# A change to a kernel

A Trainium2 kernel in raw Bass. Each change is traced through the code before it is run; then its result is given, and at the end why.

## The inputs

From the reference program:

~~~python
kernel_name = 'mk_prb_d2_jaxref_r8_4e878e'
~~~

The reference program's inputs, by name, type and shape:

~~~text
L0_attn_x: float32 [16, 512, 128]
L0_attn_W_DQ: float32 [64, 8]
L0_attn_W_UQ: float32 [8, 64]
L0_attn_W_DKV: float32 [128, 8]
L0_attn_W_UKV: float32 [16, 128]
L0_attn_W_QR: float32 [64, 8]
L0_attn_W_KR: float32 [64, 8]
L0_attn_W_O: float32 [8, 8]
L0_attn_q_norm_w: float32 [8]
L0_attn_k_norm_w: float32 [8]
L0_ffn_W_r: float32 [128, 128]
L0_ffn_W_k: float32 [128, 128]
L0_ffn_W_v: float32 [128, 128]
L0_ffn_mu_r: float32 [128]
L0_ffn_mu_k: float32 [128]
L1_attn_w_qkv: float32 [128, 384]
L1_attn_w_proj: float32 [128, 128]
L1_attn_b_proj: float32 [128]
L1_ffn_fc1_A: float32 [32, 128, 64]
L1_ffn_fc1_B: float32 [32, 64, 512]
L1_ffn_fc2_A: float32 [32, 512, 64]
L1_ffn_fc2_B: float32 [32, 64, 128]
L1_ffn_fc1_logits: float32 [32]
L1_ffn_fc2_logits: float32 [32]
~~~

## The kernel

This version passes the check below. Parts that the changes do not touch are left out, as marked.

~~~python
import collections
import math
from contextlib import ExitStack
from itertools import zip_longest
import numpy as np
import concourse.bass as bass
from concourse import mybir
F32 = mybir.dt.float32
BF16 = mybir.dt.bfloat16
I32 = mybir.dt.int32
U16 = mybir.dt.uint16
ALU = mybir.AluOpType
ACT = mybir.ActivationFunctionType
AX_X = mybir.AxisListType.X
P = 128
NB, T, D = 16, 512, 128
H, HD = 16, 8
NT = T // P
G = 4
NG = H // G
FF = 512
NF = FF // P
PRIM, RANK = 32, 64
NC = PRIM * RANK // P
VW, PAIR = 32, 2
NPAIR = NG // PAIR
ACC = VW // PAIR
SCALE = float(HD) ** -0.5
LN_EPS = 1e-5
RMS_EPS = 1.1920929e-07
NEG = -1e30
TWO_MINUS_ONES = -(1.0 + 0xBF80 / 2.0 ** 23)
PHI = (1.0 + math.sqrt(5.0)) / 2.0
GELU_C, GELU_K = 0.7978845608028654, 0.044715
Q_PARTS = (0, 0, 1, 0, 1, 2)
K_PARTS = (0, 1, 0, 2, 1, 0)
TERMS = len(Q_PARTS)
BROW = 48
BIAS_ROWS = 4 * 3
MROW = BROW + BIAS_ROWS
KROWS = MROW + 2
E, HALF = 2, P // 2
STACK_DMAS = 2 * E * TERMS
MROW_DMAS = 2
FIRST, LAST = -2, NB
COMPOSE_FROM = 24
BOTH = 3
ST_BANKS, MAX_BANKS = 3, 4
PACKS = {
    0: (((0, 0),), ((2, 0), (2, 2)), ((0, 1),), ((1, 0), (3, 0)), ((0, 2),), ((1, 1), (3, 1)), ((0, 3),),
        ((2, 1), (2, 3)), ((1, 2), (3, 2)), ((1, 3), (3, 3))),
    1: tuple(((kt, j),) for kt in range(NT) for j in (1, 0, 3, 2)),
}
TILES = [[(p, pack, tile) for p, pack in enumerate(PACKS[layer]) for tile in pack] for layer in range(2)]
PACK_ROWS = len(PACKS[0])
EXPS = [len(PACKS[layer]) for layer in range(2)]
def beside_tiles(layer):
    seen, order = collections.Counter(), []
    for _, _, (kt, j) in TILES[layer]:
        e, qt = 1 - j % E, NT - 1 - kt
        order.append((e + E * seen[e, qt], qt))
        seen[e, qt] += 1
    return order
BESIDE = [beside_tiles(layer) for layer in range(2)]
def max_blocks(i):
    _, pack, tile = TILES[0][i]
    qt = BESIDE[0][i][1]
    if qt == 1:
        column, diagonal = 2 * P * pack.index(tile), (P, 3 * P)
    elif qt == NT - 1:
        column, diagonal = 0, (3 * P,)
    else:
        column, diagonal = (0 if qt == 2 else 3 * P), (2 * P, 3 * P)
    return column, (diagonal if tile == pack[-1] else None)
def max_column(j, qt):
    return 2 * NT * (j % E) + NT * (j // E) + qt
def place(layer, kt, j):
    if layer == 1:
        return G * kt + j, 0, T
    width = T - P * kt
    row, column = {0: (j, 0), 1: (G + j, 0), 3: (G + j, T - P), 2: (2 * G + j % 2, 2 * P * (j // 2))}[kt]
    return row, column, width
WORK_USES = {
    0: {"MT0": (2, 0, 0), "FR": (6, 0, 1), "FK": (9, 0, 1), "XT": (14, 0, 2), "FV": (15, 0, 1),
        "OA": (16, 0, -1), "MT1": (19, 0, 0), "PJ0": (22, 0, 2), "PJ1": (24, 0, 2), "PJ2": (27, 0, 2),
        "PJ3": (31, 0, 2), "MT2": (32, 0, 0), "FT": (35, 0, 1), "QT": (47, 1, 2), "OB": (49, 0, 0),
        "MT3": (54, 0, 1), "KT": (59, 1, 2)},
    1: {"H0": (3, 0, 1), "MT0": (4, 0, 0), "H1": (9, 0, 1), "H2": (15, 0, 1), "MT1": (17, 0, 0),
        "OA": (19, 0, -1), "XT": (21, 0, 2), "AT": (25, 0, -1), "H3": (28, 0, 1), "PR": (30, 0, -1),
        "VP": (33, 0, 1), "MT2": (35, 0, 0), "QT": (42, 1, 2), "KT": (44, 2, 2), "OB": (48, 0, 0),
        "Y0": (53, 0, 1), "Y1": (57, 0, 1), "MT3": (59, 0, 1), "Y2": (61, 0, 1), "Y3": (62, 0, 1)},
}
BY_DVE = ("OA", "OB", "FV", "QT", "KT", "PR")
OTHER_WORK = {
    0: {"MIX": (2, 1), "LN": (3, 2), "NORM": (7, 2), "VALUES": (15, 1), "POST": (21, -1),
        "STORE": (26, -1), "SQUARE": (32, 2), "MEAN": (35, 2), "ROOT": (38, 2), "SCALE_QK": (43, 2)},
    1: {"LN": (3, 2), "NORM": (18, 2), "BESIDE": (22, -1), "STORE": (34, -1)},
}
def bf16_parts(x):
    parts, left = [], np.asarray(x, np.float64)
    for _ in range(3):
        bits = left.astype(np.float32).view(np.uint32)
        bits = ((bits + 0x7FFF + ((bits >> 16) & 1)) >> 16).astype(np.uint32)
        parts.append(bits.astype(np.uint16))
        left = left - (bits << 16).view(np.float32).astype(np.float64)
    return parts
# ... lines 107 to 113 left out
    def sign_bits(x):
        return np.where(x > 0, 0x3F80, np.where(x < 0, 0xBF80, 0)).astype(np.uint16)
# ... lines 116 to 125 left out
    def __init__(self, layer, number, i=None):
        self.layer, self.number, self.i = layer, number, i
    def has(self, off):
        return 0 <= self.number + off < NB
    def parity(self, off):
        return (self.number + off) % 2
    def due(self, name, slot):
        at = {**WORK_USES[self.layer], **OTHER_WORK[self.layer]}[name]
        return at[0] == slot and self.has(at[-1])
    def out(self, name, slot, more=0):
        at, later, off = WORK_USES[self.layer][name]
        return at + later + more == slot and self.has(off)
    def after(self, name, slot, later):
        at, off = OTHER_WORK[self.layer][name]
        return at + later == slot and self.has(off)
    def count(self, per, extra=0, off=0):
        fixed = per * (self.number + off) + extra
        return fixed if self.i is None else self.i * (2 * per) + fixed
    def packs(self, layer, u, number, off=0):
        return EXPS[layer] * (NG * (self.number + off) + u) + number
    def use(self, key):
        return USES[self.layer, self.number, key]
Use = collections.namedtuple("Use", "ring bank before full taken")
def slots_in_order():
    for n in range(FIRST, LAST + 1 - BOTH):
        yield from ((Body(0, n), slot) for slot in range(NG * NT * G))
    for n in range(BOTH):
        for slot in range(NG * NT * G):
            yield Body(0, LAST + 1 - BOTH + n), slot
            yield Body(1, FIRST + n), slot
    for n in range(FIRST + BOTH, LAST + 1):
        yield from ((Body(1, n), slot) for slot in range(NG * NT * G))
# ... lines 158 to 160 left out
    def add(key, ring, layer, semaphore, full=None):
        counts[layer, semaphore] += 1
        at = len(rings[ring])
        before = rings[ring][at - banks[ring]] if at >= banks[ring] else None
        taken = (layer, semaphore, counts[layer, semaphore])
        rings[ring].append(taken)
        uses[key] = Use(ring, at % banks[ring], before, full, taken[1:])
    for body, slot in slots_in_order():
        layer, u, i = body.layer, slot // (NT * G), slot % (NT * G)
# ... lines 170 to 182 left out
USES = ring_uses()
def run(body):
    for _ in body:
        pass
def run_first_layer(eng, body):
    for n in range(FIRST + 2, LAST + 1 - BOTH):
        run(body(Body(0, n)))
def run_both_layers(body):
    for n in range(BOTH):
        for _ in zip_longest(body(Body(0, LAST + 1 - BOTH + n)), body(Body(1, FIRST + n))):
            pass
def run_second_layer(eng, body):
    for n in range(FIRST + BOTH, LAST + 1):
        run(body(Body(1, n)))
def wait(eng, sem, value):
    if not isinstance(value, int) or value > 0:
        eng.wait_ge(sem, value)
def wait_apart(eng, sem, value, passed):
    if not isinstance(value, int):
        eng.wait_ge(sem, value)
        eng.sem_inc(passed, 1)
    elif value > 0:
        eng.wait_ge(sem, value)
def build(nc, a, out):
    x_in = a["L0_attn_x"]
    x1_dram = nc.dram_tensor("x1_between_layers", (NB, T, D), F32).ap()
    parts_dram = nc.dram_tensor("parts_scratch", (2, 3, P, T), BF16).ap()
    x_src = {0: x_in, 1: x1_dram}
    x_dst = {0: x1_dram.rearrange("b t d -> (b t) d"), 1: out.rearrange("b t d -> (b t) d")}
# ... lines 212 to 217 left out
    with ExitStack() as ctx:
        def sb(name, shape, dt=F32):
            return ctx.enter_context(nc.sbuf_tensor(name, shape, dt))
        def sem(name):
            return ctx.enter_context(nc.semaphore(name))
        s1 = ctx.enter_context(nc.psum_tensor("scores_for_max", [P, MAX_BANKS, T], F32))
        st = ctx.enter_context(nc.psum_tensor("scores_transposed", [P, ST_BANKS, T], F32))
        acc = ctx.enter_context(nc.psum_tensor("pv_acc", [P, T], F32))
# ... lines 226 to 234 left out
        x_tile = sb("x_tile", [P, NT, D])
        xn = sb("xn", [P, NT, D])
        x_res = sb("x_res", [P, NT, D])
        x_new = sb("x_new", [P, NT, D])
# ... lines 239 to 241 left out
        ffn = sb("ffn", [P, 2, NT, D])
        rest = sb("rest", [P, 2, T])
        fa = sb("fa", [P, T])
        fb = sb("fb", [P, T])
        fc = sb("fc", [P, T])
        fd = sb("fd", [P, T])
        stats = sb("stats", [P, NT, 6])
        mv = sb("mv", [P, NT, 2])
        rstd = sb("rstd", [P, NT])
        sqr = sb("sqr", [P, NT, 2 * P])
        ssq = sb("ssq", [P, NT * 32])
        rrms = sb("rrms", [P, NT * 32])
        maxs = sb("maxs", [P, 2, G * NT])
        msp = sb("msp", [P, 2, G * NT], BF16)
        mT = sb("mT", [2 * G * NT, P], BF16)
        rsum = sb("rsum", [P, NT * G * PAIR])
        half = sb("minus_half", [P, NT * 32])
        ident = sb("ident", [P, P])
# ... lines 260 to 263 left out
        blocks = sb("blocks", [P, P])
        near_bias = sb("near_bias", [P, NT, P])
        slots_now = sb("slots_now", [P, 2, NT], I32)
        a_batch = sb("a_batch", [P, NT], I32)
        wcat = sb("wcat", [P, 4, P])
        wrkv = sb("wrkv", [P, 3, P])
        mu = sb("mu", [P, 4])
        normw = sb("normw", [P, 2, HD])
        wqkv = sb("wqkv", [P, 3 * P])
        wproj = sb("wproj", [P, P])
        bproj = sb("bproj", [P, P])
        w1 = sb("w1", [P, FF])
        w2 = sb("w2", [P, NF, D])
# ... lines 277 to 291 left out
        rep_chain = sem("rep_chain")
        passed = sem("passed")
        ready = sem("ready")
        S = []
        for layer in range(2):
# ... lines 297 to 307 left out
        ENGINES = 5
        SETUP_LOADS, LATER_LOADS = 18, 10
        def border(eng, n):
            eng.drain().then_inc(ready, 1)
            eng.wait_ge(ready, ENGINES * n)
# ... lines 313 to 316 left out
        def load_for_compose(eng, n):
            stage, name = compose_loads[n]
            eng.dma_start(stage.rearrange("p (c n) -> p c n", c=NC),
                          a[name].rearrange("(c p) n -> p c n", p=P)).then_inc(compose_in[n], 16)
# ... lines 321 to 360 left out
                def load_bias(side, p):
                    for e in range(E):
                        row = HALF * e + BROW
                        sp.dma_start((qs, ks)[side][p][row:row + BIAS_ROWS, :, :].bitcast(U16),
                                     bias_dram[side].unsqueeze(1).broadcast_to([BIAS_ROWS, H // E, T])
                                     ).then_inc(bias_in, 16)
                def load_x(of, batch):
                    if of == 1:
                        sp.wait_ge(S[0]["xn_done"], NT * NB)
                        sp.wait_ge(S[0]["x_stored"], 16 * NT * (batch + 1))
                    wait(sp, S[of]["xn_done"], NT * batch)
                    sp.dma_start(x_tile[:], x_src[of][batch].rearrange("(t p) f -> p t f", p=P)
                                 ).then_inc(S[of]["x_loaded"], 16)
# ... lines 374 to 429 left out
        def _(pe):
# ... lines 431 to 442 left out
            def compose_first(slot):
                c = (slot - COMPOSE_FROM) // 2
                if slot < COMPOSE_FROM or slot % 2 or c >= NC:
                    return
                if c == 0:
                    pe.wait_ge(setup_dve, 6)
                    pe.wait_ge(compose_in[1], 16)
                last = mm(acc[:], stage_a1[:, P * c:P * c + P], stage_b1[:, FF * c:FF * c + FF],
                          start=(c == 0), stop=(c == NC - 1))
                if c == NC - 1:
                    last.then_inc(setup_pe, 1)
            def compose_second(slot):
                f, c = slot // NC, slot % NC
                if slot == 0:
                    pe.wait_ge(setup_dve, 7)
                    pe.wait_ge(stage_free, 1)
                    pe.wait_ge(compose_in[2], 16)
                last = mm(acc[:, P * f:P * f + P], stage_a2[:, FF * c + P * f:FF * c + P * f + P],
                          stage_b2[:, P * c:P * c + P], start=(c == 0), stop=(c == NC - 1))
                if slot == NF * NC - 1:
                    last.then_inc(setup_pe, 1)
            def body(B):
                s, layer = S[B.layer], B.layer
                def claim(key):
                    use = B.use(key) if isinstance(key, str) else key
                    if use.before:
                        layer_, semaphore, count = use.before
                        pe.wait_ge(S[layer_][semaphore], count)
                    return (st, s1)[use.ring][:, use.bank, :]
                def taken_out(name):
                    pe.wait_ge(s[B.use(name).taken[0]], B.use(name).taken[1])
# ... lines 474 to 542 left out
                def other(slot):
                    u, full = slot // 16, s["work_full"]
                    mo, mu_ = (u + 1) // NG, (u + 1) % NG
                    for name, oo, pair in (("OA", -1, 1), ("OB", 0, 0)):
                        if B.due(name, slot):
                            work = claim(name)
                            pe.wait_ge(s["acc_taken"], B.count(NPAIR, pair + 1, oo))
                            for qt in range(NT):
                                last = tr(work[:, P * qt:P * qt + P], accS[:, P * qt:P * qt + P], ident[:])
                            last.then_inc(full, 1)
                    if B.due(f"MT{u}", slot):
                        work = claim(f"MT{u}")
                        pe.wait_ge(s["msplit"], B.count(2 * NG, 2 * mu_ + 2, mo))
                        tr(work[0:2 * G * NT, 0:P // 2].bitcast(BF16), msp[:].rearrange("p a b -> p (a b)"),
                           identb[:]).then_inc(full, 1)
                    if B.due("XT", slot):
                        work = claim("XT")
                        pe.wait_ge(s["xn_done"], B.count(NT, NT, 2))
                        for t in range(NT):
                            last = tr(work[:, P * t:P * t + P], xn[:, t, :], ident[:])
                        last.then_inc(full, 1)
                    if layer == 0:
                        for n, name in enumerate(("FR", "FK")):
                            if B.due(name, slot):
                                work = claim(name)
                                pe.wait_ge(s["mix_done"], B.count(4, 2 * n + 2, 1))
                                mm(work, wrkv[:, n, :], (fa, fb)[n][:], start=True, stop=True).then_inc(full, 1)
                        if B.due("FV", slot):
                            work = claim("FV")
                            pe.wait_ge(s["kact_done"], B.count(1, 1, 1))
                            mm(work, wrkv[:, 2, :], fd[:], start=True, stop=True).then_inc(full, 1)
                        for t in range(NT):
                            if B.due(f"PJ{t}", slot):
                                work = claim(f"PJ{t}")
                                if t == 0:
                                    taken_out("XT")
                                mm(work, xnT[:, B.parity(2), 1 + P * t:1 + P * t + P],
                                   wcat[:].rearrange("p a n -> p (a n)"), start=True, stop=True).then_inc(full, 1)
                        if B.due("FT", slot):
                            work = claim("FT")
                            taken_out("FV")
                            for t in range(NT):
                                last = tr(work[:, P * t:P * t + P], fa[:, P * t:P * t + P], ident[:])
                            last.then_inc(full, 1)
                        for side, name in enumerate(("QT", "KT")):
                            if B.due(name, slot):
                                work = claim(name)
                                if side == 0:
                                    pe.wait_ge(s["rms"], B.count(4, 4, 2))
                                else:
                                    pe.wait_ge(s["k_done"], B.count(2, 2, 2))
                                for t in range(NT):
                                    last = tr(work[:, P * t:P * t + P], big[:, t, P * side:P * side + P], ident[:])
                                last.then_inc(full, 1)
                    else:
                        for f in range(NF):
                            if B.due(f"H{f}", slot):
                                work = claim(f"H{f}")
                                mm(work, w1[:, P * f:P * f + P], xnT[:, B.parity(1), 1:T + 1],
                                   start=True, stop=True).then_inc(full, 1)
                        if B.due("AT", slot):
                            work = claim("AT")
# ... lines 605 to 663 left out
        def _(act):
# ... lines 665 to 671 left out
            def body(B):
                s, layer = S[B.layer], B.layer
                full, taken = s["work_full"], s["act_taken"]
                def filled(name):
                    act.wait_ge(full, B.use(name).full)
                    return (st, s1)[B.use(name).ring][:, B.use(name).bank, :]
                def other(slot):
                    u = slot // 16
                    mo, mu_ = (u + 1) // NG, (u + 1) % NG
                    if B.out(f"MT{u}", slot):
                        work = filled(f"MT{u}")
                        if layer == 1 and B.number == FIRST + 1:
                            act.wait_ge(S[0]["mrow_loaded"], NG * 16 * MROW_DMAS * NB)
                        wait(act, s["mrow_loaded"], B.count(NG * 16 * MROW_DMAS, 16 * MROW_DMAS * mu_, mo))
                        fn(mT[:], work[0:2 * G * NT, 0:P // 2].bitcast(BF16), ACT.Copy).then_inc(taken, 1)
                    if B.out("XT", slot):
                        work = filled("XT")
                        fn(xnT[:, B.parity(2), 1:T + 1], work, ACT.Copy).then_inc(taken, 1)
                    for side, name in enumerate(("QT", "KT")):
                        if B.due(name, slot):
                            first_part(side)
                        if B.out(name, slot, 1):
                            second_part(side)
                    if layer == 0:
                        if B.out("FR", slot):
                            work = filled("FR")
                            fn(fc[:], work, ACT.Tanh, scale=0.5).then_inc(taken, 1)
                        if B.out("FK", slot):
                            work = filled("FK")
                            fn(fd[:], work, ACT.Relu).then_inc(taken, 1)
                        for t in range(NT):
                            if B.out(f"PJ{t}", slot):
                                work = filled(f"PJ{t}")
                                if t == 0:
                                    wait(act, s["vals_done"], B.count(1, 0, 2))
                                fn(big[:, t, :], work, ACT.Copy).then_inc(taken, 1)
                        if B.due("VALUES", slot):
                            wait(act, s["pv_done"], B.count(NG * NT, 0))
                            fn(vals[:, B.parity(1), :, :, 0:HD],
                               big[:, :, 3 * P:4 * P].rearrange("p t (h d) -> p t h d", h=H), ACT.Copy
                               ).then_inc(s["vals_done"], 1)
                        if B.out("FT", slot):
                            work = filled("FT")
                            if B.has(-1):
                                act.wait_ge(s["post"], B.count(2, 2, -1))
                            fn(ffn[:, B.parity(1)].rearrange("p t d -> p (t d)"), work, ACT.Copy, scale=0.5
                               ).then_inc(taken, 1)
                        if B.due("SQUARE", slot):
                            act.wait_ge(taken, B.use("PJ3").taken[1])
                            fn(sqr[:], big[:, :, 0:2 * P], ACT.Square).then_inc(s["sq_done"], 1)
                        if B.due("ROOT", slot):
                            act.wait_ge(s["rms"], B.count(4, 3, 2))
                            fn(rrms[:], ssq[:], ACT.Sqrt).then_inc(s["root_done"], 1)
                    else:
                        for f in range(NF):
                            if B.out(f"H{f}", slot):
                                work = filled(f"H{f}")
                                wait(act, s["hidden_done"], B.count(NF, f, 1))
                                fn(fd[:], work, ACT.Copy)
                                fn(fa[:], work, ACT.Square, scale=GELU_K ** 0.5).then_inc(taken, 1)
                            if B.out(f"H{f}", slot, 3):
                                act.wait_ge(s["gelu"], B.count(NF, f + 1, 1))
                                fn(fc[:], fb[:], ACT.Tanh, scale=GELU_C).then_inc(s["tanh_done"], 1)
                        if B.out("AT", slot):
                            work = filled("AT")
                            fn(attT[:], work, ACT.Copy).then_inc(taken, 1)
                        if B.out("VP", slot):
                            work = filled("VP")
# ... lines 740 to 752 left out
                def first_part(side):
                    work = filled(("QT", "KT")[side])
                    if layer == 1 and B.number == FIRST:
                        act.wait_ge(S[0]["parts_stored"], 32 * NB)
                    wait(act, s["parts_stored"], B.count(32, 0, 2))
                    fn(parts[:, side, 0, :], work, ACT.Copy).then_inc(s["part0_done"], 1)
                def second_part(side):
                    act.wait_ge(s["dve_taken"], B.use(("QT", "KT")[side]).taken[1])
                    fn(parts[:, side, 1, :], rest[:, side], ACT.Copy).then_inc(s["part1_done"], 1)
# ... lines 762 to 796 left out
        def _(dve):
            v = nc.vector
            def weigh(l):
                dve.wait_ge(compose_in[3 * l], 16)
                rows = (stage_a1, stage_b2)[l].rearrange("p (c n) -> p c n", c=NC)
                v.tensor_tensor(rows, rows, lcol[:, l, :].unsqueeze(2).broadcast_to([P, NC, P]),
                                ALU.mult).then_inc(setup_dve, 1)
            def set_up():
# ... lines 805 to 826 left out
                for l in range(2):
                    for two, rows in enumerate((slice(0, 64), slice(64, P))):
                        own = lall[rows, l, :].rearrange("p (c two) -> p two c", two=2)[:, two, :]
                        last = v.tensor_scalar(lcol[rows, l, :], own, lst[rows, l, 3:4], None, ALU.mult)
                last.then_inc(rep_chain, 1)
                dve.wait_ge(rep_chain, 3)
                dve.wait_ge(setup_pe, 2)
                v.tensor_tensor(wcat[:], s1[:, 0, :].rearrange("p (a n) -> p a n", a=4),
                                blocks[:].unsqueeze(1).broadcast_to([P, 4, P]), ALU.mult)
                v.tensor_tensor(normw[:, 1, :], normw[:, 0, :], normw[:, 1, :], ALU.mult).then_inc(rep_chain, 1)
                dve.wait_ge(rep_chain, 4)
                other_map = wcat[:, 2, :].rearrange("p (h d) -> p h d", h=H)
                v.tensor_tensor(other_map, other_map, normw[:, 0, :].unsqueeze(1).broadcast_to([P, H, HD]), ALU.mult)
                v.memset(xnT[:, :, 0:1], 0.0).then_inc(setup_dve, 1)
                weigh(0)
            def before_second_body():
                weigh(1)
                dve.wait_ge(setup_pe, 3)
                v.tensor_copy(w1[:], acc[:]).then_inc(stage_free, 1)
                dve.wait_ge(later_in, 16 * LATER_LOADS)
                v.tensor_scalar(mu[:, 2:4], mu[:, 0:2], -1.0, 1.0, ALU.mult, ALU.add).then_inc(rep_chain, 1)
                dve.wait_ge(rep_chain, 5)
            def after_second_body():
                dve.wait_ge(setup_pe, 4)
                v.tensor_scalar(w2[:].rearrange("p f d -> p (f d)"), acc[:], 0.5, None, ALU.mult
                                ).then_inc(stage_free, 1)
                v.memset(vals[:, 1], 0.0).then_inc(rep_chain, 1)
                dve.wait_ge(rep_chain, 6)
                v.memset(vals[:, 1, :, :, HD:HD + 1].rearrange("p t h d -> p (t h) d"), 1.0
                         ).then_inc(stage_free, 1)
            def body(B):
                s, layer = S[B.layer], B.layer
                full, taken = s["work_full"], s["dve_taken"]
                def filled(name):
                    dve.wait_ge(full, B.use(name).full)
                    return (st, s1)[B.use(name).ring][:, B.use(name).bank, :]
                def link(op, name, per, n, off):
                    op.then_inc(s[name], 1)
                    dve.wait_ge(s[name], B.count(per, n, off))
                def other(slot):
                    u = slot // 16
                    for name, oo, pair in (("OA", -1, 1), ("OB", 0, 0)):
                        if B.out(name, slot):
                            work = filled(name)
                            heads = work.rearrange("p (x c) -> p x c", c=ACC)
                            if B.has(-1):
                                before = Body(layer, B.number - 1).use("OB") if name == "OA" else B.use("OA")
                                dve.wait_ge(taken, before.taken[1])
                            link(v.reciprocal(rsum[:], heads[:, :, HD]), "rec", NPAIR, pair + 1, oo)
                            if pair == 0 and layer == 0 and B.has(oo - 1):
                                dve.wait_ge(s["post"], B.count(2, 2, oo - 1))
                            if pair == 0 and layer == 1 and B.number + oo == 0:
                                dve.wait_ge(S[0]["post"], 2 * NB)
                            for n in range(PAIR):
                                first = G * HD * (PAIR * pair + n)
                                last = v.tensor_tensor(
# ... lines 883 to 885 left out
                                    .unsqueeze(3).broadcast_to([P, NT, G, HD]), ALU.mult)
                            last.then_inc(taken, 1)
                    if B.due("LN", slot):
                        dve.wait_ge(s["x_loaded"], B.count(16, 16, 2))
                        for t in range(NT):
                            last = v.bn_stats(stats[:, t, :], x_tile[:, t, :])
                        last.then_inc(s["ln"], 1)
                        wait_apart(dve, s["ln"], B.count(3, 1, 2), passed)
                        for t in range(NT):
                            last = v.bn_aggr(mv[:, t, :], stats[:, t, :])
                        link(last, "ln", 3, 2, 2)
                        v.tensor_scalar(mv[:, :, 1], mv[:, :, 1], LN_EPS, None, ALU.add).then_inc(s["ln"], 1)
                    if B.due("NORM", slot):
                        dve.wait_ge(s["pow_ln"], B.count(1, 1, 2))
                        for t in range(NT):
                            v.tensor_scalar(xn[:, t, :], x_tile[:, t, :], mv[:, t, 0:1], rstd[:, t:t + 1],
                                            ALU.subtract, ALU.mult).then_inc(s["xn_done"], 1)
                    for side, name in enumerate(("QT", "KT")):
                        if B.out(name, slot):
                            leave_rest(side)
                    if layer == 0:
                        if B.due("MIX", slot):
                            xt = xnT[:, B.parity(1), :]
                            for n, mix in enumerate((fa, fb)):
                                link(v.tensor_scalar(mix[:], xt[:, 1:T + 1], mu[:, n:n + 1], None, ALU.mult),
                                     "mix_done", 4, 2 * n + 1, 1)
                                v.scalar_tensor_tensor(out=mix[:], in0=xt[:, 0:T], scalar=mu[:, 2 + n:3 + n],
                                                       in1=mix[:], op0=ALU.mult, op1=ALU.add
                                                       ).then_inc(s["mix_done"], 1)
                        if B.out("FV", slot):
                            work = filled("FV")
                            v.scalar_tensor_tensor(out=fa[:], in0=fc[:], scalar=1.0, in1=work,
                                                   op0=ALU.add, op1=ALU.mult).then_inc(taken, 1)
                        if B.due("MEAN", slot):
                            dve.wait_ge(s["sq_done"], B.count(1, 1, 2))
                            link(v.reduce_sum(ssq[:].rearrange("p (t x) -> p t x", t=NT),
                                              sqr[:].rearrange("p t (x d) -> p t x d", d=HD), AX_X),
                                 "rms", 4, 1, 2)
# ... lines 924 to 946 left out
                def leave_rest(side):
                    work = filled(("QT", "KT")[side])
                    if layer == 1 and B.number == FIRST:
                        dve.wait_ge(S[0]["part2_done"], 2 * NB)
                    dve.wait_ge(s["part0_done"], B.count(2, side + 1, 2))
                    v.tensor_tensor(rest[:, side], work, parts[:, side, 0, :], ALU.subtract).then_inc(taken, 1)
                def gelu_inner(f):
                    dve.wait_ge(s["act_taken"], B.use(f"H{f}").taken[1])
                    v.scalar_tensor_tensor(out=fb[:], in0=fa[:], scalar=1.0, in1=fd[:], op0=ALU.add,
                                           op1=ALU.mult).then_inc(s["gelu"], 1)
                def gelu_outer(f):
                    dve.wait_ge(s["tanh_done"], B.count(NF, f + 1, 1))
                    if f == 0 and B.number == FIRST + 1:
                        dve.wait_ge(S[0]["vals_done"], NB)
                    v.scalar_tensor_tensor(out=big[:, f, :], in0=fc[:], scalar=1.0, in1=fd[:],
                                           op0=ALU.add, op1=ALU.mult).then_inc(s["hidden_done"], 1)
                def reduce_tiles(of, su, m):
                    bank, column = of.use(("max", su, m)).bank, max_column(*BESIDE[1][m])
                    if m % 2 == 0 and of.use(("max", su, m + 1)).bank == bank + 1:
                        return
                    dve.wait_ge(s["s1_ready"], of.packs(1, su, m + 1))
                    if m % 2 == 1 and of.use(("max", su, m - 1)).bank == bank - 1:
                        column = max_column(*BESIDE[1][m - 1])
                        v.reduce_max(maxs[:, su % 2, :].rearrange("p (e x) -> p e x", e=E)[:, :, column],
                                     s1[:, bank - 1:bank + 1, :], AX_X).then_inc(s["red_done"], 2)
                    else:
                        v.reduce_max(maxs[:, su % 2, column:column + 1], s1[:, bank, :], AX_X
                                     ).then_inc(s["red_done"], 1)
# ... lines 975 to 1016 left out
        def _(pool):
# ... lines 1018 to 1021 left out
            def clear_first_buffers():
                g.memset(vals[:, 0], 0.0).then_inc(setup_pool, 1)
                g.memset(stacks[:, :, 0, :].bitcast(F32), 0.0).then_inc(setup_pool, 1)
                g.memset(stacks[:, :, 1, :].bitcast(F32), TWO_MINUS_ONES).then_inc(setup_pool, 1)
                pool.wait_ge(setup_pool, 4)
                g.memset(vals[:, 0, :, :, HD:HD + 1].rearrange("p t h d -> p (t h) d"), 1.0).then_inc(setup_pool, 1)
                pool.wait_ge(setup_pool, 5)
            def body(B):
                s, layer = S[B.layer], B.layer
                def third_part(side):
                    pool.wait_ge(s["part1_done"], B.count(2, side + 1, 2))
                    g.tensor_tensor(parts[:, side, 2, :], rest[:, side], parts[:, side, 1, :],
                                    ALU.subtract).then_inc(s["part2_done"], 1)
                def store():
                    first = B.i is None and B.number == 1
                    if not first:
                        wait(pool, s["x_stored"], B.count(16 * NT, 0, -1))
                        g.tensor_tensor(slots_now[:, layer, :], slots_now[:, layer, :], a_batch[:], ALU.add
                                        ).then_inc(s["slots_moved"], 1)
                        wait_apart(pool, s["slots_moved"], B.count(1, 0, -1), passed)
                    if layer == 0:
                        pool.wait_ge(s["post"], B.count(2, 2, -1))
                    else:
                        pool.wait_ge(s["dve_taken"], B.use("PR").taken[1])
                    for t in range(NT):
                        g.indirect_dma_start(x_dst[layer],
                                             bass.IndirectOffsetOnAxis(slots_now[:, layer, t:t + 1], 0),
                                             x_new[:, t, :], None).then_inc(s["x_stored"], 16)
                def other(slot):
                    if B.due("STORE", slot):
                        store()
                    if B.after("LN", slot, 1):
                        pool.wait_ge(s["ln"], B.count(3, 3, 2))
                        g.tensor_tensor(rstd[:], mv[:, :, 1], half[:, 0:NT], ALU.pow).then_inc(s["pow_ln"], 1)
                    if layer == 0:
                        if B.out("FK", slot, 1):
                            pool.wait_ge(s["act_taken"], B.use("FK").taken[1])
                            g.tensor_tensor(fd[:], fd[:], fd[:], ALU.mult).then_inc(s["kact_done"], 1)
                        if B.due("POST", slot):
                            pool.wait_ge(s["dve_taken"], B.use("OA").taken[1])
                            pool.wait_ge(s["res_loaded"], B.count(16, 16, -1))
                            wait(pool, s["x_stored"], B.count(16 * NT, 0, -1))
                            g.tensor_tensor(x_new[:], x_res[:], att[:], ALU.add).then_inc(s["post"], 1)
                            pool.wait_ge(s["post"], B.count(2, 1, -1))
                            g.tensor_tensor(x_new[:], x_new[:], ffn[:, B.parity(-1)], ALU.add
                                            ).then_inc(s["post"], 1)
                        if B.after("SCALE_QK", slot, 1):
                            pool.wait_ge(s["rms"], B.count(4, 4, 2))
                            k = big[:, :, P:2 * P]
                            kh = k.rearrange("p t (h d) -> p t h d", h=H)
                            g.tensor_tensor(kh, kh, normw[:, 1, :].unsqueeze(1).unsqueeze(1)
                                            .broadcast_to([P, NT, H, HD]), ALU.mult).then_inc(s["k_done"], 1)
                            pool.wait_ge(s["k_done"], B.count(2, 1, 2))
                            g.tensor_tensor(k, k, big[:, :, 2 * P:3 * P], ALU.add).then_inc(s["k_done"], 1)
                    else:
                        if B.due("BESIDE", slot):
                            pool.wait_ge(s["res_loaded"], B.count(16, 16, -1))
                            g.tensor_tensor(x_res[:], x_res[:], ffn[:, B.parity(-1)], ALU.add
                                            ).then_inc(s["beside_done"], 1)
                            pool.wait_ge(s["beside_done"], B.count(2, 1, -1))
                            g.tensor_tensor(x_res[:], x_res[:], bproj[:].unsqueeze(1).broadcast_to([P, NT, D]),
                                            ALU.add).then_inc(s["beside_done"], 1)
                    for side, name in enumerate(("QT", "KT")):
                        if B.out(name, slot, 2):
                            third_part(side)
                def mask(off, u, kt):
                    exps = max(n for n, pack in enumerate(PACKS[0]) if (kt, G - 1) in pack) + 1
                    wait_apart(pool, s["exp_done"], B.count(NG * EXPS[0], EXPS[0] * u + exps, off), passed)
                    row, column, width = place(0, kt, 0)
                    row += PACK_ROWS * (u % 2)
                    if kt == 2:
                        diag = probs[:, row:row + G // 2, :].rearrange("p a (b n) -> p (a b) n", n=width)[:, :, 0:P]
                    else:
                        diag = probs[:, row:row + G, column:column + P]
                    g.affine_select(out=diag, in_=diag, compare_op=ALU.is_ge, fill=0.0, base=0,
                                    pattern=[[0, G], [1, P]], channel_multiplier=-1).then_inc(s["masked"], 1)
                def split_max(u):
                    mo, mu_ = (u + 1) // NG, (u + 1) % NG
                    if B.has(mo):
                        m = maxs[:, mu_ % 2, :]
                        pool.wait_ge(s["red_done"], B.packs(layer, mu_ + 1, 0, mo))
                        g.tensor_copy(msp[:, 0, :], m).then_inc(s["msplit"], 1)
                        pool.wait_ge(s["msplit"], B.count(2 * NG, 2 * mu_ + 1, mo))
                        g.tensor_tensor(msp[:, 1, :], m, msp[:, 0, :], ALU.subtract).then_inc(s["msplit"], 1)
# ... lines 1106 to 1132 left out
def kernel(**inputs):
# ... lines 1134 to 1161 left out
    for name, value in send.items():
        value = _np.ascontiguousarray(value)
        arrays[f"in_{name}_dram"] = value
        args[name] = nc.dram_tensor(f"in_{name}_dram", value.shape, _mybir.dt.from_np(value.dtype),
                                    kind="ExternalInput").ap()
    out = nc.dram_tensor("out_0_dram", (NB, T, D), _mybir.dt.float32, kind="ExternalOutput").ap()
# ... lines 1168 to 1171 left out
~~~

## The check

Each version is built for the chip and then run in the instruction-level simulator with its race detector on. The run must end, and the outputs must be finite and agree with the reference within bounds. A version can fail by a data race, a semaphore race, a deadlock, NaN or inf, wrong values, a read of memory that it has not written, or a refusal by the build. The simulator fills memory that was never written with NaN and refuses most reads of bytes that still belong to an earlier tile.

## Change 1, to the kernel above

~~~diff
--- before.py
+++ after.py
@@ -83,7 +83,7 @@
 WORK_USES = {
     0: {"MT0": (2, 0, 0), "FR": (6, 0, 1), "FK": (9, 0, 1), "XT": (14, 0, 2), "FV": (15, 0, 1),
         "OA": (16, 0, -1), "MT1": (19, 0, 0), "PJ0": (22, 0, 2), "PJ1": (24, 0, 2), "PJ2": (27, 0, 2),
-        "PJ3": (31, 0, 2), "MT2": (32, 0, 0), "FT": (35, 0, 1), "QT": (47, 1, 2), "OB": (49, 0, 0),
+        "PJ3": (31, 0, 2), "MT2": (32, 0, 0), "QT": (47, 1, 2), "OB": (49, 0, 0),
         "MT3": (54, 0, 1), "KT": (59, 1, 2)},
     1: {"H0": (3, 0, 1), "MT0": (4, 0, 0), "H1": (9, 0, 1), "H2": (15, 0, 1), "MT1": (17, 0, 0),
         "OA": (19, 0, -1), "XT": (21, 0, 2), "AT": (25, 0, -1), "H3": (28, 0, 1), "PR": (30, 0, -1),
@@ -267,7 +267,7 @@
         a_batch = sb("a_batch", [P, NT], I32)
         wcat = sb("wcat", [P, 4, P])
         wrkv = sb("wrkv", [P, 3, P])
-        mu = sb("mu", [P, 4])
+        mu = sb("mu", [P, 2])
         normw = sb("normw", [P, 2, HD])
         wqkv = sb("wqkv", [P, 3 * P])
         wproj = sb("wproj", [P, P])
@@ -562,15 +562,24 @@
                             last = tr(work[:, P * t:P * t + P], xn[:, t, :], ident[:])
                         last.then_inc(full, 1)
                     if layer == 0:
-                        for n, name in enumerate(("FR", "FK")):
-                            if B.due(name, slot):
-                                work = claim(name)
-                                pe.wait_ge(s["mix_done"], B.count(4, 2 * n + 2, 1))
-                                mm(work, wrkv[:, n, :], (fa, fb)[n][:], start=True, stop=True).then_inc(full, 1)
+                        if B.due("FR", slot):
+                            work = claim("FR")
+                            pe.wait_ge(s["mix_done"], B.count(3, 2, 1))
+                            for t in range(NT):
+                                last = mm(work[:, P * t:P * t + P], fa[:, P * t:P * t + P], wrkv[:, 0, :],
+                                          start=True, stop=True)
+                            last.then_inc(full, 1)
+                        if B.due("FK", slot):
+                            work = claim("FK")
+                            pe.wait_ge(s["mix_done"], B.count(3, 3, 1))
+                            mm(work, wrkv[:, 1, :], fb[:], start=True, stop=True).then_inc(full, 1)
                         if B.due("FV", slot):
                             work = claim("FV")
                             pe.wait_ge(s["kact_done"], B.count(1, 1, 1))
-                            mm(work, wrkv[:, 2, :], fd[:], start=True, stop=True).then_inc(full, 1)
+                            for t in range(NT):
+                                last = mm(work[:, P * t:P * t + P], fd[:, P * t:P * t + P], wrkv[:, 2, :],
+                                          start=True, stop=True)
+                            last.then_inc(full, 1)
                         for t in range(NT):
                             if B.due(f"PJ{t}", slot):
                                 work = claim(f"PJ{t}")
@@ -578,12 +587,6 @@
                                     taken_out("XT")
                                 mm(work, xnT[:, B.parity(2), 1 + P * t:1 + P * t + P],
                                    wcat[:].rearrange("p a n -> p (a n)"), start=True, stop=True).then_inc(full, 1)
-                        if B.due("FT", slot):
-                            work = claim("FT")
-                            taken_out("FV")
-                            for t in range(NT):
-                                last = tr(work[:, P * t:P * t + P], fa[:, P * t:P * t + P], ident[:])
-                            last.then_inc(full, 1)
                         for side, name in enumerate(("QT", "KT")):
                             if B.due(name, slot):
                                 work = claim(name)
@@ -710,12 +713,6 @@
                             fn(vals[:, B.parity(1), :, :, 0:HD],
                                big[:, :, 3 * P:4 * P].rearrange("p t (h d) -> p t h d", h=H), ACT.Copy
                                ).then_inc(s["vals_done"], 1)
-                        if B.out("FT", slot):
-                            work = filled("FT")
-                            if B.has(-1):
-                                act.wait_ge(s["post"], B.count(2, 2, -1))
-                            fn(ffn[:, B.parity(1)].rearrange("p t d -> p (t d)"), work, ACT.Copy, scale=0.5
-                               ).then_inc(taken, 1)
                         if B.due("SQUARE", slot):
                             act.wait_ge(taken, B.use("PJ3").taken[1])
                             fn(sqr[:], big[:, :, 0:2 * P], ACT.Square).then_inc(s["sq_done"], 1)
@@ -844,14 +841,13 @@
                 dve.wait_ge(setup_pe, 3)
                 v.tensor_copy(w1[:], acc[:]).then_inc(stage_free, 1)
                 dve.wait_ge(later_in, 16 * LATER_LOADS)
-                v.tensor_scalar(mu[:, 2:4], mu[:, 0:2], -1.0, 1.0, ALU.mult, ALU.add).then_inc(rep_chain, 1)
-                dve.wait_ge(rep_chain, 5)
+                v.tensor_scalar(wrkv[:, 2, :], wrkv[:, 2, :], 0.5, None, ALU.mult)
             def after_second_body():
                 dve.wait_ge(setup_pe, 4)
                 v.tensor_scalar(w2[:].rearrange("p f d -> p (f d)"), acc[:], 0.5, None, ALU.mult
                                 ).then_inc(stage_free, 1)
                 v.memset(vals[:, 1], 0.0).then_inc(rep_chain, 1)
-                dve.wait_ge(rep_chain, 6)
+                dve.wait_ge(rep_chain, 5)
                 v.memset(vals[:, 1, :, :, HD:HD + 1].rearrange("p t h d -> p (t h) d"), 1.0
                          ).then_inc(stage_free, 1)
             def body(B):
@@ -906,15 +902,15 @@
                     if layer == 0:
                         if B.due("MIX", slot):
                             xt = xnT[:, B.parity(1), :]
+                            link(v.tensor_tensor(fd[:], xt[:, 1:T + 1], xt[:, 0:T], ALU.subtract), "mix_done", 3, 1, 1)
                             for n, mix in enumerate((fa, fb)):
-                                link(v.tensor_scalar(mix[:], xt[:, 1:T + 1], mu[:, n:n + 1], None, ALU.mult),
-                                     "mix_done", 4, 2 * n + 1, 1)
-                                v.scalar_tensor_tensor(out=mix[:], in0=xt[:, 0:T], scalar=mu[:, 2 + n:3 + n],
-                                                       in1=mix[:], op0=ALU.mult, op1=ALU.add
-                                                       ).then_inc(s["mix_done"], 1)
+                                v.scalar_tensor_tensor(out=mix[:], in0=fd[:], scalar=mu[:, n:n + 1], in1=xt[:, 0:T],
+                                                       op0=ALU.mult, op1=ALU.add).then_inc(s["mix_done"], 1)
                         if B.out("FV", slot):
                             work = filled("FV")
-                            v.scalar_tensor_tensor(out=fa[:], in0=fc[:], scalar=1.0, in1=work,
+                            if B.has(-1):
+                                dve.wait_ge(s["post"], B.count(2, 2, -1))
+                            v.scalar_tensor_tensor(out=ffn[:, B.parity(1)].rearrange("p t d -> p (t d)"), in0=fc[:], scalar=1.0, in1=work,
                                                    op0=ALU.add, op1=ALU.mult).then_inc(taken, 1)
                         if B.due("MEAN", slot):
                             dve.wait_ge(s["sq_done"], B.count(1, 1, 2))
~~~

### Trace

1. The diff, hunk by hunk.
- `WORK_USES[0]` loses `"FT": (35, 0, 1)`, so one PSUM ring claim and one `act_taken` step per layer-0 body disappear.
- `mu` shrinks from [P, 4] to [P, 2].
- PE: `FR` and `FV` become four matmuls each into 128-column blocks, with `fa`/`fd` slices stationary and `wrkv` moving. `FR` waits `mix_done` at `count(3, 2, 1)` and `FK` at `count(3, 3, 1)`. The `FT` transpose goes, with its `taken_out("FV")`.
- ACT: the `FT` copy into `ffn` goes, with its wait on `post` and its scale 0.5.
- DVE set-up: `wrkv[:, 2, :]` is scaled by 0.5 in place; the `mu[:, 2:4]` computation goes, and the next `rep_chain` wait becomes 5.
- DVE `MIX`: a difference goes into `fd`, then two fused operations into `fa` and `fb`; 3 increments per batch.
- DVE `FV`: the output moves from `fa` to `ffn[:, B.parity(1)]`, behind a new wait `s["post"] >= B.count(2, 2, -1)`.

2. Mixing arithmetic. Old: mu·x + (1−mu)·prev. New: (x − prev)·mu + prev. These are equal up to rounding. Only `mu[:, 0:1]` and `mu[:, 1:2]` are read, so the new width suffices for the printed uses. The lines that load `mu` are left out.

3. `mix_done` counts. For batch 0 (body −1, offset 1) `link` waits for 1, the `fa` operation makes 2 and the `fb` operation 3. `FR` waits 0+2 and reads `fa`; `FK` waits 0+3 and reads `fb`. For batch 7 the values are 22, 23, 24, and for batch 15 they are 46, 47, 48. The RAW through `fd` on the Vector engine is closed by the `link` wait. The Trainium skill says the DRAIN alone does not make such a read safe.

4. Is `fd` free when `MIX` writes it at slot 2? Its last layer-0 reader is the PE `FV` of the previous body. DVE passed `filled("FV")` there at slot 15, after those matmuls completed. ACT's Relu into `fd` waits for `FK` full, which follows `mix_done` 3, so both DVE reads of `fd` are over. Against layer 1: the last layer-0 `MIX` is in body 14 (batch 15), paired with layer-1 body −2, where `H0` has batch −1 and is not due. No overlap of `fd` arises.

5. Matmul layout. The matmul gives `lhsT.T @ rhs`. With `fa[:, P*t:P*t+P]` as lhsT and `wrkv[:, 0, :]` as rhs, the output is [token, feature] in block t. `FV` has the same layout, so `fc` and `work` agree and match `ffn` as "p (t d)", 4·128 = 512 columns, one bank. The four matmuls of one claim each start a group, but none accumulates later, and clearing bits leaves data in place. Values come out intact.

6. The factor 0.5. `wrkv[:, 2, :]` is halved once in `before_second_body`, replacing the scale of the removed copy. The operation carries no increment, but DVE queues are strict FIFO and the later `mix_done` increments follow it. PE waits on those for `FR` and `FK`, ahead of `FV`. Which load group carries `wrkv` is in lines left out.

7. `rep_chain`. Set-up ends at 4. The removed operation made 5; now `v.memset(vals[:, 1], 0.0)` makes 5 and the wait is for 5. The numbers agree.

8. `act_taken` and ring thresholds come from `ring_uses`, partly left out, through `B.use(...)`. No printed line still names `FT`.

9. The new DVE wait at `FV`. `ffn` has two parities. Body n writes parity n+1, the same as n−1, which `POST` reads as `ffn[:, B.parity(-1)]` in body n. So the write does need a guard against that read. Does the guard wait for something that comes later? The threshold is `B.count(2, 2, -1)` = 2·(n−1)+2 = 2n. `POST` is due at `(21, -1)`, slot 21 of body n, and its second increment for batch n−1 brings `post` to 2n. The removed ACT copy made this wait at slot 35, after slot 21. The DVE makes it at slot 15, since `FV` is `(15, 0, 1)` with no delay.

10. Being earlier in slots is harmless if Pool can reach slot 21 without DVE. Pool's `POST` begins with `pool.wait_ge(s["dve_taken"], B.use("OA").taken[1])`. Layer-0 `OA` is `(16, 0, -1)`, so DVE evacuates it at slot 16 of the same body, in `if B.out(name, slot)` ending in `last.then_inc(taken, 1)`. Slot 16 follows slot 15 in DVE's stream, and `FV` itself also increments `dve_taken` before it.

11. First trips by hand.
- Body −1: `FV` is due for batch 0; `B.has(-1)` asks for batch −2, false, no wait.
- Body 0: `B.has(-1)` asks for −1, false, no wait. `POST` is not due, so `post` stays 0.
- Body 1: `B.has(-1)` is true (batch 0). DVE at slot 15 waits `post >= 2`. The value is 0. Only `POST` of body 1 raises it, and it needs `dve_taken` to reach the count of body 1's `OA`, which DVE issues at slot 16 behind the blocked wait.
Neither side can move. Body 7 would need 14 and body 14 would need 28 in the same way, but body 1 is never passed.

12. Could another increment of `post` in layer 0 release it? The printed increments of `s["post"]` are the two inside `POST`, and the threshold matches exactly two per batch. Could DVE visit slot 16 before 15? The loop calling `other` is left out, but `other` takes one slot at a time, and `OA` and `FV` both sit in it keyed to 16 and 15; the slot order is ascending in `slots_in_order`. The cycle holds.

13. Weighing. Mixing, layout, scale and buffer reuse close. The cycle DVE (`FV`, slot 15) → Pool (`POST`, slot 21) → DVE (`OA`, slot 16) exists on every schedule from layer-0 body 1 on, and no output can complete. The forecast is that the run stops in a deadlock with DVE waiting on `post` for 2 and Pool waiting on `dve_taken`.

Verdict before the run: it deadlocks (chance of passing: 3 in 100).

### Result

The version deadlocked.

~~~text
DeadlockException: Deadlock detected!
simulate(): machine quiescent with 12 timeline(s) still parked — deadlock:
  Core 0: DVE waits for PL, PL waits for DVE.
  Core 0: DVE is stuck at I-21509 (TensorScalarPtr, kernel.py:913): post_0 (Sem147) is 0 and must be >= 2. PL I-26048 (TensorTensor, kernel.py:1060) would add 1, but comes 1 instruction after I-26047, where PL is stuck; 31 more instructions would add to it.
  Core 0: PL is stuck at I-26047 (EventSemaphore, just before kernel.py:1060): dve_taken_0 (Sem123) is 9 and must be >= 11. DVE I-21509 (TensorScalarPtr, kernel.py:913) would add 1, but DVE is stuck at it; 70 more instructions would add to it.
  Core 0: ACT is stuck at I-15869 (EventSemaphore, just before kernel.py:689): work_full_0 (Sem121) is 39 and must be >= 40. PE I-2510 (Matmult, kernel.py:556) would add 1, but comes 4 instructions after I-2505, where PE is stuck; 216 more instructions would add to it.
  Core 0: PE is stuck at I-2505 (Matmult, kernel.py:528): dve_taken_0 (Sem123) is 9 and must be >= 10. DVE I-21509 (TensorScalarPtr, kernel.py:913) would add 1, but DVE is stuck at it; 70 more instructions would add to it.
  Core 0: SP is stuck at I-205 (DMACopy, kernel
~~~

## Trying a fix

Steps 9 to 11 found it: DVE needs post_0 at 2 from the first `POST`, while PL needs dve_taken_0 at 11 and it is 9. The message is cut at SP. The repair tried here lets Pool finish reading `ffn` before slot 15, without needing `OA`.

~~~diff
--- before.py
+++ after.py
@@ -93,5 +93,5 @@
 BY_DVE = ("OA", "OB", "FV", "QT", "KT", "PR")
 OTHER_WORK = {
-    0: {"MIX": (2, 1), "LN": (3, 2), "NORM": (7, 2), "VALUES": (15, 1), "POST": (21, -1),
+    0: {"MIX": (2, 1), "LN": (3, 2), "NORM": (7, 2), "KEEP": (10, -1), "VALUES": (15, 1), "POST": (21, -1),
         "STORE": (26, -1), "SQUARE": (32, 2), "MEAN": (35, 2), "ROOT": (38, 2), "SCALE_QK": (43, 2)},
     1: {"LN": (3, 2), "NORM": (18, 2), "BESIDE": (22, -1), "STORE": (34, -1)},
@@ -293,4 +293,5 @@
         passed = sem("passed")
         ready = sem("ready")
+        ffn_kept = sem("ffn_kept")
         S = []
         for layer in range(2):
@@ -910,5 +911,5 @@
                             work = filled("FV")
                             if B.has(-1):
-                                dve.wait_ge(s["post"], B.count(2, 2, -1))
+                                dve.wait_ge(ffn_kept, B.count(1, 1, -1))
                             v.scalar_tensor_tensor(out=ffn[:, B.parity(1)].rearrange("p t d -> p (t d)"), in0=fc[:], scalar=1.0, in1=work,
                                                    op0=ALU.add, op1=ALU.mult).then_inc(taken, 1)
@@ -1051,4 +1052,8 @@
                         g.tensor_tensor(rstd[:], mv[:, :, 1], half[:, 0:NT], ALU.pow).then_inc(s["pow_ln"], 1)
                     if layer == 0:
+                        if B.due("KEEP", slot):
+                            pool.wait_ge(s["dve_taken"], Body(layer, B.number - 2).use("FV").taken[1])
+                            wait(pool, s["x_stored"], B.count(16 * NT, 0, -1))
+                            g.tensor_copy(x_new[:], ffn[:, B.parity(-1)]).then_inc(ffn_kept, 1)
                         if B.out("FK", slot, 1):
                             pool.wait_ge(s["act_taken"], B.use("FK").taken[1])
@@ -1057,9 +1062,8 @@
                             pool.wait_ge(s["dve_taken"], B.use("OA").taken[1])
                             pool.wait_ge(s["res_loaded"], B.count(16, 16, -1))
-                            wait(pool, s["x_stored"], B.count(16 * NT, 0, -1))
-                            g.tensor_tensor(x_new[:], x_res[:], att[:], ALU.add).then_inc(s["post"], 1)
+                            pool.wait_ge(ffn_kept, B.count(1, 1, -1))
+                            g.tensor_tensor(x_new[:], x_new[:], x_res[:], ALU.add).then_inc(s["post"], 1)
                             pool.wait_ge(s["post"], B.count(2, 1, -1))
-                            g.tensor_tensor(x_new[:], x_new[:], ffn[:, B.parity(-1)], ALU.add
-                                            ).then_inc(s["post"], 1)
+                            g.tensor_tensor(x_new[:], x_new[:], att[:], ALU.add).then_inc(s["post"], 1)
                         if B.after("SCALE_QK", slot, 1):
                             pool.wait_ge(s["rms"], B.count(4, 4, 2))
~~~

Pool copies `ffn` into `x_new` at slot 10, after the earlier stores and before the `fd` product that `FV` already needs. DVE then waits only for that copy, so `OA` is reachable. `post` still rises by two per batch, and `x_res` is still read by its first step. The risks are the added semaphore, the changed rounding order, and faults of change 1 that the deadlock hid in left-out lines; the closed cycle outweighs them. Chance of passing: 82 in 100.

The patched version passed the check.

The run confirms that the cycle is gone and that ring uses, counts and values hold in the patched version, which was not run on a chip. The patch cures the fault: `ffn` is read at slot 10, without `OA`. It adds a copy on Pool, a semaphore and an earlier wait for `x_stored`; `PE`'s `FT` work stays removed. No run tested the added `dve_taken` wait alone.

## Why change 1 failed

The rule comes from the code and the message: an engine parked on a wait issues nothing behind it, so a wait must not need an increment that depends on that engine's own later work.

Before the change the wait on `post` stood in the ACT copy at slot 35. DVE only wrote `fa` at slot 15, so it went on to `OA`, which released `POST` at slot 21; the guard could hold only ACT's copy and what stands behind it, and the `OA` of that body needs neither.

A chip would hang too (not run): the Trainium skill's page on debugging hangs lists an unsatisfiable set of semaphore waits as a cause.

The trace in hindsight. The forecast was right, by the right cause; steps 9 to 11 decided it and hold. Step 6 rests the unsignalled `wrkv` scaling on "DVE queues are strict FIFO" and on the later `mix_done` increments, which PE waits on ahead of `FV`. The patched version keeps that line and passed, so the check raised nothing against it. Step 12 took DVE's slot order from `slots_in_order`, since the loop calling `other` is left out; the message confirms that DVE stands at `FV` with `OA` not done. Steps 2, 6 and 8 left unseen loads and `ring_uses` open, and the pass shows no fault there.

To carry over. When a guarded write moves to another engine or an earlier slot, list what the engine that satisfies the guard still needs from the waiting engine, and check that those increments are issued before the new wait, starting with the first body in which the guard is active.
